# A change to a kernel

A Trainium2 kernel in Tile for eight cores. Each change is traced through the code before it is run; then its result is given, and at the end why.

## The inputs

From the reference program:

~~~python
kernel_name = 'mk_flamingo_gated_d1_seqx_r4_8085e8'
~~~

The reference program's inputs, by name, type and shape, before any split over the cores:

~~~text
x: bfloat16 [32, 100, 512]
ctx_1024: bfloat16 [32, 361, 256]
g_xattn: bfloat16 [1]
g_ffn: bfloat16 [1]
L0_xattn_Wq: bfloat16 [512, 2048]
L0_xattn_Wk: bfloat16 [256, 2048]
L0_xattn_Wv: bfloat16 [256, 2048]
L0_xattn_Wo: bfloat16 [2048, 512]
L0_xattn_gq: bfloat16 [128]
L0_xattn_gk: bfloat16 [128]
L0_ffn_w_gate: bfloat16 [2048, 512]
L0_ffn_w_up: bfloat16 [2048, 512]
L0_ffn_w_down: bfloat16 [512, 2048]
~~~

## The kernel

This version passes the check below.

~~~python
import heapq
import math
import concourse.bass as bass
import concourse.tile as tile
from concourse import mybir
from concourse.masks import make_identity
F32 = mybir.dt.float32
BF16 = mybir.dt.bfloat16
ACT = mybir.ActivationFunctionType
ALU = mybir.AluOpType
AX = mybir.AxisListType
ALL = ("core_a", "core_b", "hbm")
GROUPS = [list(range(8))]
MAGIC = 12582912.0
SHIFT, BOUND = 50.0, 120.0
NB, S, SKV, DIM, CD, H, D, FF = 4, 100, 361, 512, 256, 16, 128, 2048
CH = [(0, 128), (128, 128), (256, 105)]
NBUF = {"k": 2, "s": 2, "a": 2, "m": 1, "w": 1}
def input_shard_spec():
    return {
        "x": (ALL, None, None),
        "ctx_1024": (ALL, None, None),
        "L0_ffn_w_gate": (ALL, None),
        "L0_ffn_w_up": (ALL, None),
        "L0_ffn_w_down": (None, ALL),
    }
def kernel(tc: tile.TileContext, ins: dict, outs: list) -> None:
    nc = tc.nc
    V, A, P, T, SY = nc.vector, nc.scalar, nc.gpsimd, nc.tensor, nc.sync
    x, ctx = ins["x"], ins["ctx_1024"]
    out = outs[0]
    with tc.sbuf_pool(name="pp", bufs=1) as pp, tc.psum_pool(name="psum", bufs=1) as ps:
        wpool = tc.sbuf_pool(name="wp", bufs=1)
        wp = wpool.__enter__()
        def bank(tag, shape, dt=F32):
            return ps.tile(shape, dt, tag=tag, name="ps_" + tag, bufs=NBUF[tag])
        A.preload_act_table_set("natural_log_exp_and_others")
        x_sb = pp.tile([S, NB, DIM], BF16, name="x_sb")
        wo = pp.tile([128, H, DIM], BF16, name="wo")
        gat = pp.tile([128, 8, 3072], BF16, name="gat")
        loc = wp.tile([128, 3072], BF16, name="loc")
        wq = pp.tile([128, 4, H * D], BF16, name="wq")
        wk = pp.tile([128, 2, H * D], BF16, name="wk")
        wv = pp.tile([128, 2, H * D], BF16, name="wv")
        ctxn = pp.tile([128, NB, 3, CD], BF16, name="ctxn")
        ctxTs = {}
        xnT = pp.tile([128, 4, NB, S], BF16, name="xnT")
        g2 = pp.tile([128, 2], BF16, name="g2")
        gs = pp.tile([128, 1], F32, name="gs")
        gg = pp.tile([128, 2], BF16, name="gg")
        tgx = pp.tile([128, 2], F32, name="tgx")
        ws = pp.tile([128, 3], F32, name="ws")
        idq = pp.tile([S, S], F32, name="idq")
        idq3 = pp.tile([S, S], F32, name="idq3")
        cst = pp.tile([128, 4], F32, name="cst")
        wgn = wp.tile([128, 2, DIM], BF16, name="wgn")
        wun = wp.tile([128, 2, DIM], BF16, name="wun")
        wdn = wp.tile([128, 4, 256], BF16, name="wdn")
        dens = pp.tile([S, 16, 4], F32, name="dens")
        gsf = pp.tile([128, 1], F32, name="gsf")
        gb = pp.tile([128, 1], F32, name="gb")
        bad = pp.tile([128, 1], F32, name="bad")
        okc = pp.tile([S, 8, 1], F32, name="okc")
        flag = pp.tile([1, 1], mybir.dt.int32, name="flag")
        mcx = pp.tile([S, NB], F32, name="mcx")
        x1 = pp.tile([S, NB, DIM], F32, name="x1")
        identf = pp.tile([128, 128], F32, name="identf")
        identb = pp.tile([128, 128], BF16, name="identb")
        make_identity(nc, identb[:])
        V.tensor_copy(identf[:], identb[:])
        wqv = ins["L0_xattn_Wq"][:, :].rearrange("(c p) n -> p c n", p=128)
        wkv = ins["L0_xattn_Wk"][:, :].rearrange("(c p) n -> p c n", p=128)
        wvv = ins["L0_xattn_Wv"][:, :].rearrange("(c p) n -> p c n", p=128)
        def ld_ctx(b, e):
            e.dma_start(out=ctxn[:, b, 0:2, :], in_=ctx[b, 0:256, :].rearrange("(j p) c -> p j c", p=128))
            e.dma_start(out=ctxn[0:105, b, 2, :], in_=ctx[b, 256:361, :])
        def ld_w(t, v, g):
            SY.dma_start(out=t[:, :, g * 512:(g + 1) * 512], in_=v[:, :, g * 512:(g + 1) * 512])
        A.dma_start(out=x_sb[:, 0, :], in_=x[0, :, :])
        ld_ctx(0, SY)
        ld_w(wk, wkv, 0)
        ld_w(wq, wqv, 0)
        P.dma_start(out=g2[:, 0:1], in_=ins["L0_xattn_gq"][:].rearrange("(p o) -> p o", o=1))
        P.dma_start(out=g2[:, 1:2], in_=ins["L0_xattn_gk"][:].rearrange("(p o) -> p o", o=1))
        P.dma_start(out=gg[:, 0:1], in_=ins["g_xattn"][:].rearrange("(p o) -> p o", p=1).broadcast_to([128, 1]))
        P.dma_start(out=gg[:, 1:2], in_=ins["g_ffn"][:].rearrange("(p o) -> p o", p=1).broadcast_to([128, 1]))
        ld_w(wk, wkv, 1)
        ld_w(wq, wqv, 1)
        SY.dma_start(out=x_sb[:, 1:4, :], in_=x[1:4, :, :].rearrange("b s d -> s b d"))
        ld_w(wv, wvv, 0)
        SY.dma_start(out=wgn[:], in_=ins["L0_ffn_w_gate"][:, :].rearrange("(j p) c -> p j c", p=128))
        SY.dma_start(out=wun[:], in_=ins["L0_ffn_w_up"][:, :].rearrange("(j p) c -> p j c", p=128))
        SY.dma_start(out=wdn[:], in_=ins["L0_ffn_w_down"][:, :].rearrange("(j p) c -> p j c", p=128))
        for g in range(2, 4):
            ld_w(wk, wkv, g)
            ld_w(wq, wqv, g)
            ld_w(wv, wvv, g - 1)
        ld_w(wv, wvv, 3)
        for b in range(1, NB):
            ld_ctx(b, SY)
        SY.dma_start(out=wo[:], in_=ins["L0_xattn_Wo"][:, :].rearrange("(h p) n -> p h n", p=128))
        onesb = pp.tile([128, 1], BF16, name="onesb")
        V.memset(onesb[:], 1.0)
        onesf = pp.tile([128, 128], F32, name="onesf")
        V.memset(onesf[:], 1.0 / (FF * DIM))
        magic = pp.tile([128, 1], F32, name="magic")
        V.memset(magic[:], MAGIC)
        kqs = []
        for i in range(6):
            t = pp.tile([128, 384], BF16, name=f"kq{i}")
            V.memset(t[:, SKV:384], 0.0)
            kqs.append(t)
        cur = [0]
        def cp(dst, src, e):
            if e == "x":
                e = "v" if cur[0] in hot else "a"
            if e == "a":
                A.activation(dst, src, ACT.Copy)
            else:
                V.tensor_copy(dst, src)
        hot = set()
        def rsqrt(dst, src, scale):
            A.activation(dst, src, ACT.Ln, scale=scale, bias=1e-5)
            A.activation(dst, dst, ACT.Exp, scale=-0.5)
        def ln1(b):
            st = pp.tile([S, 6], F32, name="st", bufs=2)
            mv = pp.tile([S, 2], F32, name="mv", bufs=2)
            rs = pp.tile([S, 1], F32, name="rs", bufs=2)
            V.bn_stats(st[:], x_sb[:, b, :])
            V.bn_aggr(mv[:], st[:])
            yield 0.3 if b == 0 else 1
            rsqrt(rs[:], mv[:, 1:2], 1.0)
            yield 0.4 if b == 0 else 1
            xn = pp.tile([S, DIM], BF16, name="xn", bufs=2)
            V.tensor_scalar(xn[:], x_sb[:, b, :], mv[:, 0:1], rs[:], op0=ALU.subtract, op1=ALU.mult)
            yield 0.4 if b == 0 else 1.7
            pt = bank("s", [128, 4, S], BF16)
            for c in range(4):
                T.transpose(pt[:, c, :], xn[:, c * 128:(c + 1) * 128], identb[:S, :S])
            A.activation(xnT[:, :, b, :], pt[:], ACT.Copy)
        def ctx_t(b):
            pt = bank("s", [128, 2, 384], BF16)
            for c in range(2):
                for (o, n) in CH:
                    T.transpose(pt[:, c, o:o + n], ctxn[:n, b, o // 128, c * 128:(c + 1) * 128], identb[:n, :n])
            ctxTs[b] = pp.tile([128, 2, 384], BF16, name="ctxT", bufs=2)
            cp(ctxTs[b][:, :, 0:SKV], pt[:, :, 0:SKV], "v" if b else "a")
        def bcast(dst, col, n=S):
            T.matmul(dst, col.broadcast_to([n, 128]), identb[:n, :n], start=True, stop=True)
        part = pp.tile([128, 3, 2], F32, name="part")
        parts = pp.tile([128, 8, 6], F32, name="parts")
        thr = pp.tile([128, 6], F32, name="thr")
        def wabs():
            for i, w in enumerate((wgn, wun, wdn)):
                for hf in range(2):
                    jk = wp.tile([128, 512], BF16, name="jk", bufs=1)
                    src = w[:].rearrange("p a b -> p (a b)")[:, hf * 512:(hf + 1) * 512]
                    if hf == 0:
                        A.activation(jk[:], src, ACT.Abs, accum_out=part[:, i, hf:hf + 1])
                    else:
                        V.tensor_reduce(part[:, i, hf:hf + 1], src, axis=AX.X, op=ALU.add, apply_absolute_value=True)
                    yield 0.5
            with tc.collective(replica_groups=GROUPS, shared_outs=[parts[:]], sems=1) as cc:
                (recv,) = cc.sems
                inc = cc.remote_dma_broadcast_einops(parts[:], part[:].rearrange("p f h -> p (f h)"), remote_sem=recv, repeat="R p f -> S p R f")
                cc.wait_inc(recv, inc, acquire=[parts[:]])
        def wquant():
            tot = pp.tile([128, 3], F32, name="tot")
            V.tensor_reduce(tot[:], parts[:].rearrange("p r (f h) -> p f r h", h=2), axis=AX.XY, op=ALU.add)
            pm = bank("w", [128, 3])
            T.matmul(pm[:], onesf[:], tot[:], start=True, stop=True)
            yield 0.3
            V.tensor_scalar(ws[:], pm[:], 1e-5, None, op0=ALU.max)
            V.tensor_scalar(thr[:, 0:3], ws[:], 0.5, None, op0=ALU.mult)
            V.tensor_scalar(thr[:, 3:6], ws[:], -0.5, None, op0=ALU.mult)
            V.tensor_scalar(cst[:, 0:1], ws[:, 0:1], 0.15, -1.0, op0=ALU.min, op1=ALU.mult)
            V.scalar_tensor_tensor(bad[:], ws[:, 0:1], 0.15, bad[:], op0=ALU.is_gt, op1=ALU.max)
            V.tensor_tensor(cst[:, 1:2], ws[:, 0:1], ws[:, 1:2], op=ALU.mult)
            V.tensor_scalar(cst[:, 2:3], ws[:, 2:3], 1.0 / 127.0, None, op0=ALU.mult)
            V.tensor_scalar(idq[:], identf[:S, :S], cst[:S, 1:2], 127.0, op0=ALU.mult, op1=ALU.mult)
            V.tensor_scalar(idq3[:], identf[:S, :S], ws[:S, 1:2], 127.0, op0=ALU.mult, op1=ALU.mult)
        def wquant_v(i, half):
            w = (wgn, wun, wdn)[i]
            if i < 2:
                src = w[:, half, :].rearrange("p (d e) -> p d e", d=4)
            else:
                src = w[:, :, half * 128:(half + 1) * 128]
            lo = wp.tile([128, 4, 128], BF16, name="lo", bufs=2)
            wt = wp.tile([128, 4, 128], BF16, name="wt", bufs=3)
            V.tensor_scalar(lo[:], src, thr[:, 3 + i:4 + i], None, op0=ALU.is_lt)
            V.scalar_tensor_tensor(wt[:], src, thr[:, i:i + 1], lo[:], op0=ALU.is_gt, op1=ALU.subtract)
            yield 1.1
            pt = bank("s", [128, 4, 128], BF16)
            for d in range(4):
                T.transpose(pt[:, d, :], wt[:, d, :], identb[:])
            if i < 2:
                dst = loc[:, i * 1024:(i + 1) * 1024].rearrange("p (d e) -> p d e", d=4)[:, :, half * 128:(half + 1) * 128]
            else:
                dst = loc[:, 2048 + half * 512:2048 + (half + 1) * 512].rearrange("p (d e) -> p d e", d=4)
            cp(dst, pt[:], "av"[half])
        def wgather():
            with tc.collective(replica_groups=GROUPS, shared_outs=[gat[:]], sems=1) as cc:
                (recv,) = cc.sems
                inc = cc.remote_dma_broadcast_einops(gat[:], loc[:], remote_sem=recv, repeat="R p f -> S p R f")
                cc.wait_inc(recv, inc, acquire=[gat[:]])
        U = [{} for _ in range(16)]
        oTs = {}
        def q_mm(u):
            b, g = u // 4, u % 4
            pq = bank("a", [128, 4, S])
            for hl in range(4):
                h = g * 4 + hl
                for c in range(4):
                    T.matmul(pq[:, hl, :], wq[:, c, h * D:(h + 1) * D], xnT[:, c, b, :], start=c == 0, stop=c == 3)
            qb = pp.tile([128, 4, S], BF16, name="qb", bufs=3)
            cp(qb[:], pq[:], "a")
            U[u]["qb"] = qb
            yield 1.2
            q2 = pp.tile([128, 4, S], BF16, name="q2", bufs=2)
            V.tensor_tensor(q2[:], qb[:], qb[:], op=ALU.mult)
            U[u]["qb"], U[u]["q2"] = qb, q2
        def norms(u):
            m = U[u]["m"]
            for hl in range(4):
                T.matmul(m[:S, 12 + hl:13 + hl], U[u]["q2"][:, hl, :], onesb[:], start=True, stop=True)
            rk = pp.tile([128, 12], F32, name="rk", bufs=3)
            rf = pp.tile([S, 4], F32, name="rf", bufs=2)
            rq = pp.tile([S, 4], BF16, name="rq", bufs=2)
            A.activation(rf[:], m[:S, 12:16], ACT.Ln, scale=1.0 / D, bias=1e-5)
            A.activation(rk[:], m[:, 0:12], ACT.Ln, scale=1.0 / D, bias=1e-5)
            A.activation(rq[:], rf[:], ACT.Exp, scale=-0.5)
            A.activation(rk[:], rk[:], ACT.Exp, scale=-0.5)
            U[u]["rk"], U[u]["rq"] = rk, rq
        def q_norm(u, gs=gs):
            qb, rq = U[u]["qb"], U[u]["rq"]
            pb = bank("a", [128, 4, S])
            for hl in range(4):
                bcast(pb[:, hl, :], rq[:, hl:hl + 1])
            qn = pp.tile([128, 4, S], BF16, name="qn", bufs=2)
            V.scalar_tensor_tensor(qn[:], qb[:], gs[:], pb[:], op0=ALU.mult, op1=ALU.mult)
            U[u]["qn"] = qn
        def k_mm(u, hl):
            b, g = u // 4, u % 4
            h = g * 4 + hl
            if hl == 0:
                U[u]["kts"], U[u]["kqs"] = [], []
                U[u]["m"] = bank("m", [128, 20])
            pk = bank("k", [128, SKV])
            for c in range(2):
                T.matmul(pk[:], wk[:, c, h * D:(h + 1) * D], ctxTs[b][:, c, 0:SKV], start=c == 0, stop=c == 1)
            kt = pp.tile([128, SKV], BF16, name="kt", bufs=13)
            V.tensor_copy(kt[:], pk[:])
            kq = kqs[(u * 4 + hl) % 6]
            if hl == 0:
                A.activation(kq[:, 0:SKV], pk[:], ACT.Square)
            else:
                e = V if hl == 3 and cur[0] not in hot else P
                e.tensor_tensor(kq[:, 0:SKV], kt[:], kt[:], op=ALU.mult)
            U[u]["kts"].append(kt)
            U[u]["kqs"].append(kq)
        def k_ss(u, hl):
            for j in range(3):
                T.matmul(U[u]["m"][:, hl * 3 + j:hl * 3 + j + 1], U[u]["kqs"][hl][:, j * 128:(j + 1) * 128], onesb[:], start=True, stop=True)
        def score(u, hl, safe=False):
            kts, rk, qn = U[u]["kts"], U[u]["rk"], U[u]["qn"]
            if hl == 0:
                U[u]["pT"] = pp.tile([128, 3, 4, S], BF16, name="pT", bufs=2)
            pT = U[u]["pT"]
            sc = bank("s", [128, 3, S])
            for j, (o, n) in enumerate(CH):
                T.matmul(sc[:n, j, :], kts[hl][:, o:o + n], qn[:, hl, :], start=True, stop=True)
            if safe:
                sf = fp.tile([128, 4, S], F32, name="hs", bufs=2)
                pr = bank("w", [S, SKV])
                for j, (o, n) in enumerate(CH):
                    V.tensor_scalar(sf[:n, j, :], sc[:n, j, :], rk[:n, hl * 3 + j:hl * 3 + j + 1], None, op0=ALU.mult)
                    T.transpose(pr[:, o:o + n], sf[:n, j, :], identf[:n, :n])
                top = fp.tile([S, 1], F32, name="top", bufs=2)
                V.tensor_reduce(top[:], pr[:], axis=AX.X, op=ALU.max)
                pb = bank("w", [128, S])
                T.matmul(pb[:], top[:].broadcast_to([S, 128]), identf[:S, :S], start=True, stop=True)
                for j, (o, n) in enumerate(CH):
                    V.tensor_tensor(sf[:n, j, :], sf[:n, j, :], pb[:n, :], op=ALU.subtract)
                    A.activation(pT[:n, j, hl, :], sf[:n, j, :], ACT.Exp)
                return
            for j, (o, n) in enumerate(CH):
                A.activation(pT[:n, j, hl, :], sc[:n, j, :], ACT.Exp, scale=rk[:n, hl * 3 + j:hl * 3 + j + 1], bias=-SHIFT)
        def den(u):
            pT = U[u]["pT"]
            sm = pp.tile([128, 4, S], BF16, name="sm", bufs=2)
            e = P if u < 15 else V
            e.tensor_tensor(sm[:], pT[:, 0], pT[:, 1], op=ALU.add)
            e.tensor_tensor(sm[0:105], sm[0:105], pT[0:105, 2], op=ALU.add)
            U[u]["sm"] = sm
        def den_mm(u):
            sm = U[u]["sm"]
            m = U[u + 3].get("m") if u + 3 < 16 else None
            if m is None:
                m = bank("m", [128, 20])
            for hl in range(4):
                T.matmul(m[:S, 16 + hl:17 + hl], sm[:, hl, :], onesb[:], start=True, stop=True)
            V.tensor_scalar(dens[:, u, :], m[:S, 16:20], 1e-35, None, op0=ALU.max)
            rd = pp.tile([S, 4], BF16, name="rd", bufs=2)
            with nc.allow_low_precision("bf16 multiplier of a bf16 matmul"):
                V.reciprocal(rd[:], dens[:, u, :])
            U[u]["rd"] = rd
        def check_range():
            ok = pp.tile([S, 64], F32, name="ok")
            okn = pp.tile([S, 1], F32, name="okn")
            V.tensor_scalar(ok[:], dens[:].rearrange("p u h -> p (u h)"), 1e-30, None, op0=ALU.is_ge)
            V.tensor_reduce(okn[:], ok[:], axis=AX.X, op=ALU.add)
            with tc.collective(replica_groups=GROUPS, shared_outs=[okc[:]], sems=1) as cc:
                (recv,) = cc.sems
                inc = cc.remote_dma_broadcast_einops(okc[:], okn[:], remote_sem=recv, repeat="R p f -> S p R f")
                cc.wait_inc(recv, inc, acquire=[okc[:]])
            yield 3
            pf = bank("m", [1, 8])
            T.matmul(pf[:], onesf[:S, 0:1], okc[:, :, 0], start=True, stop=True)
            cnt = pp.tile([1, 1], F32, name="cnt")
            V.tensor_reduce(cnt[:], pf[:], axis=AX.X, op=ALU.add)
            V.scalar_tensor_tensor(flag[:], cnt[:], (8 * S * 64 - 0.5) / (FF * DIM), bad[0:1, :], op0=ALU.is_lt, op1=ALU.max)
        def pv(u, c):
            b, pT = u // 4, U[u]["pT"]
            if c == 0:
                U[u]["am"] = pp.tile([128, 2, 4, S], BF16, name="am", bufs=2)
            pa = bank("a", [128, 4, S])
            for j, (o, n) in enumerate(CH):
                T.matmul(pa[:], ctxn[:n, b, j, c * 128:(c + 1) * 128], pT[:n, j, :, :], start=j == 0, stop=j == 2)
            cp(U[u]["am"][:, c], pa[:], "x" if c == 0 else "a")
        def den_b(u):
            pb = bank("a", [128, 4, S])
            for hl in range(4):
                bcast(pb[:, hl, :], U[u]["rd"][:, hl:hl + 1])
            rb = pp.tile([128, 4, S], BF16, name="rb", bufs=2)
            A.activation(rb[:], pb[:], ACT.Copy)
            U[u]["rb"] = rb
        def o_mm(u):
            b, g = u // 4, u % 4
            po = bank("a", [128, 4, S])
            for hl in range(4):
                h = g * 4 + hl
                for c in range(2):
                    T.matmul(po[:, hl, :], wv[:, c, h * D:(h + 1) * D], U[u]["am"][:, c, hl, :], start=c == 0, stop=c == 1)
            if g == 0:
                oTs[b] = pp.tile([128, H, S], BF16, name="oT", bufs=2)
            V.tensor_tensor(oTs[b][:, g * 4:g * 4 + 4, :], po[:], U[u]["rb"][:], op=ALU.mult)
        F = [{} for _ in range(NB)]
        def wo_mm(b, i):
            if i == 0:
                F[b]["pw"] = bank("w", [S, DIM])
            pw = F[b]["pw"]
            for h in range(4 * i, 4 * i + 4):
                T.matmul(pw[:], oTs[b][:, h, :], wo[:, h, :], start=h == 0, stop=h == H - 1)
        def ln2(b):
            dl = (1.25, 1, 0.8, 0.5) if b < 3 else (0.55, 0.6, 0.4, 0)
            pw = F[b]["pw"]
            V.scalar_tensor_tensor(x1[:, b, :], pw[:], tgx[:S, 0:1], x_sb[:, b, :], op0=ALU.mult, op1=ALU.add)
            st = pp.tile([S, 6], F32, name="st2", bufs=2)
            mv = pp.tile([S, 2], F32, name="mv2", bufs=2)
            rs = pp.tile([S, 1], F32, name="rs2", bufs=2)
            V.bn_stats(st[:], x1[:, b, :])
            V.bn_aggr(mv[:], st[:])
            yield dl[0]
            rsqrt(rs[:], mv[:, 1:2], 1.0)
            y = fp.tile([S, DIM], F32, name="y", bufs=2)
            V.tensor_scalar(y[:], x1[:, b, :], mv[:, 0:1], None, op0=ALU.subtract)
            mx = pp.tile([S, 1], F32, name="mx", bufs=2)
            V.tensor_reduce(mx[:], y[:], axis=AX.X, op=ALU.max, apply_absolute_value=True)
            yield dl[1]
            V.tensor_scalar(mcx[:, b:b + 1], mx[:], rs[:], 1e-5, op0=ALU.mult, op1=ALU.max)
            r = pp.tile([S, 1], F32, name="r", bufs=2)
            V.reciprocal(r[:], mcx[:, b:b + 1])
            V.tensor_scalar(r[:], r[:], 127.0, rs[:], op0=ALU.mult, op1=ALU.mult)
            yield dl[3]
            yf = y
            A.activation(yf[:], y[:], ACT.Identity, scale=r[:], bias=magic[:S])
            yield dl[2]
            xq = fp.tile([S, DIM], BF16, name="xq", bufs=2)
            V.tensor_scalar(xq[:], yf[:], MAGIC + 127.0, MAGIC, op0=ALU.min, op1=ALU.subtract)
            V.tensor_scalar(xq[:], xq[:], mcx[:, b:b + 1], 1.0 / 127.0, op0=ALU.mult, op1=ALU.mult)
            F[b]["xq"] = xq
        def xq_t(b):
            xq = F[b]["xq"]
            px = bank("s", [128, 4, S], BF16)
            for c in range(4):
                T.transpose(px[:, c, :], xq[:, c * 128:(c + 1) * 128], identb[:S, :S])
            xqT = fp.tile([128, 4, S], BF16, name="xqT", bufs=2)
            A.activation(xqT[:], px[:], ACT.Copy)
            F[b]["xqT"] = xqT
            F[b]["ht"] = fp.tile([128, 16, S], F32, name="ht", bufs=2)
            F[b]["m4"] = fp.tile([128, 4, S], F32, name="m4", bufs=2)
        def gate_up(b, f0, tag, silu):
            xqT, ht = F[b]["xqT"], F[b]["ht"]
            pg = bank(tag, [128, 2, 2, S])
            for w in range(2):
                for i in range(2):
                    for d in range(4):
                        o = w * 1024 + d * 256 + i * 128
                        T.matmul(pg[:, w, i, :], gat[:, f0 // 2, o:o + 128], xqT[:, d, :], start=d == 0, stop=d == 3)
            sg = fp.tile([128, 2, S], F32, name="sg", bufs=3)
            if silu:
                A.activation(sg[:], pg[:, 0], ACT.Silu, scale=ws[:, 0:1])
                yield 0.25
                V.tensor_tensor(ht[:, f0:f0 + 2, :], sg[:], pg[:, 1], op=ALU.mult)
                yield 0.3
            else:
                up = fp.tile([128, 2, S], F32, name="up", bufs=3)
                cp(up[:], pg[:, 1], "av"[f0 // 2 % 2] if b < 2 else "a")
                A.activation(sg[:], pg[:, 0], ACT.Exp, scale=cst[:, 0:1])
                yield 0.4
                V.tensor_tensor(up[:], up[:], pg[:, 0], op=ALU.mult)
                A.activation(sg[:], sg[:], ACT.Ln, bias=1.0)
                yield 0.15
                A.activation(sg[:], sg[:], ACT.Exp, scale=-1.0)
                yield 0.3
                V.tensor_tensor(ht[:, f0:f0 + 2, :], sg[:], up[:], op=ALU.mult)
                yield 0.6
            m4 = F[b]["m4"]
            if f0 in (2, 6, 10):
                V.tensor_reduce(m4[:, f0 // 4, :], ht[:, f0 - 2:f0 + 2, :].rearrange("p f t -> p t f"), axis=AX.X, op=ALU.max, apply_absolute_value=True)
            if f0 == 12:
                V.tensor_reduce(m4[:, 3, :], ht[:, 12:14, :].rearrange("p f t -> p t f"), axis=AX.X, op=ALU.max, apply_absolute_value=True)
                V.tensor_tensor(m4[:, 0:2, :], m4[:, 0:2, :], m4[:, 2:4, :], op=ALU.max)
                V.tensor_tensor(m4[:, 0, :], m4[:, 0, :], m4[:, 1, :], op=ALU.max)
            if f0 == 14:
                V.tensor_reduce(m4[:, 2, :], ht[:, 14:16, :].rearrange("p f t -> p t f"), axis=AX.X, op=ALU.max, apply_absolute_value=True)
        def quant(b, full=False):
            pt = bank("s", [S, 2, 128])
            T.transpose(pt[:, 0, :], F[b]["m4"][:, 0, :], identf[:])
            T.transpose(pt[:, 1, :], F[b]["m4"][:, 2, :], identf[:])
            mh = pp.tile([S, 1], F32, name="mh", bufs=2)
            wsc = ws[:S, 1:2] if full else cst[:S, 1:2]
            V.tensor_reduce(mh[:], pt[:], axis=AX.XY, op=ALU.max)
            V.tensor_scalar(mh[:], mh[:], wsc, 1e-5, op0=ALU.mult, op1=ALU.max)
            rr = pp.tile([S, 1], F32, name="rr", bufs=2)
            V.reciprocal(rr[:], mh[:])
            F[b]["rr"], F[b]["mh"] = rr, mh
        def quant_b(b, dl=1.0, full=False):
            ht, mh = F[b]["ht"], F[b]["mh"]
            pb = bank("s", [128, 1, S])
            T.matmul(pb[:, 0, :], F[b]["rr"][:].broadcast_to([S, 128]), (idq3 if full else idq)[:], start=True, stop=True)
            so = pp.tile([S, 1], F32, name="so", bufs=2)
            V.tensor_scalar(so[:], mh[:], cst[:S, 2:3], tgx[:S, 1:2], op0=ALU.mult, op1=ALU.mult)
            F[b]["so"] = so
            rb = pb
            hq = fp.tile([128, 16, S], BF16, name="hq", bufs=1)
            F[b]["hq"] = hq
            for f in range(0, 16, 4):
                yield dl
                hs = fp.tile([128, 4, S], F32, name="hs", bufs=2)
                V.tensor_tensor(hs[:], ht[:, f:f + 4, :], rb[:].broadcast_to([128, 4, S]), op=ALU.mult)
                V.tensor_scalar(hq[:, f:f + 4, :], hs[:], MAGIC, MAGIC, op0=ALU.add, op1=ALU.subtract)
        def down(b, i):
            if i == 0:
                F[b]["po"] = bank("w", [S, DIM])
            po, hq = F[b]["po"], F[b]["hq"]
            for f in range(4 * i, 4 * i + 4):
                o = 2048 + (f % 2) * 512
                T.matmul(po[:], hq[:, f, :], gat[:, f // 2, o:o + 512], start=f == 0, stop=f == 15)
        def out_b(b):
            po, so = F[b]["po"], F[b]["so"]
            ob = fp.tile([S, DIM], BF16, name="ob", bufs=2)
            V.scalar_tensor_tensor(ob[:], po[:], so[:], x1[:, b, :], op0=ALU.mult, op1=ALU.add)
            F[b]["ob"] = ob
        def send(b):
            ob = F[b]["ob"]
            ev = fp.tile([S, 8, DIM], BF16, name="ev", bufs=1)
            with tc.collective(replica_groups=GROUPS, shared_outs=[ev[:]], sems=1) as cc:
                (recv,) = cc.sems
                inc = cc.remote_dma_broadcast_einops(ev[:], ob[:], remote_sem=recv, repeat="R p f -> S p R f")
                cc.wait_inc(recv, inc, acquire=[ev[:]])
            SY.dma_start(out=out[:, :, :].rearrange("(r b) s d -> b s r d", r=8)[b], in_=ev[:])
        ET = mybir.EngineType
        fp, fpool = None, []
        plan, plan_n = [], []
        def at(t, *fs):
            for f in fs:
                heapq.heappush(plan, (t, len(plan_n), f))
                plan_n.append(0)
        def run():
            while plan:
                t, _, f = heapq.heappop(plan)
                cur[0] = math.floor(t)
                g = f() if callable(f) else f
                if g is not None:
                    d = next(g, None)
                    if d is not None:
                        at(t + d, g)
        def open_fp():
            nonlocal fp
            wpool.__exit__(None, None, None)
            fpool.append(tc.sbuf_pool(name="fp", bufs=1, reuse_waits="tile"))
            fp = fpool[0].__enter__()
        for u in range(16):
            t = 4 * u
            for hl in range(4):
                at(t + hl, lambda u=u, hl=hl: score(u, hl))
                at(t - 8 + hl + 0.2, lambda u=u, hl=hl: k_mm(u, hl))
                at(t - 6 + hl + 0.8, lambda u=u, hl=hl: k_ss(u, hl))
            at(t - 8 + 0.5 if u else -4.5, lambda u=u: q_mm(u))
            at(t - 3 + 0.85, lambda u=u: norms(u))
            at(t - 2 + 0.5, lambda u=u: q_norm(u))
            o = (3.9, 5.5, 6.1, 6.25, 8.1, 9.1) if u < 15 else (4.5, 4.55, 4.85, 5, 5.45, 5.6)
            at(t + o[0], lambda u=u: den(u))
            at(t + o[1], lambda u=u: pv(u, 0))
            at(t + o[2], lambda u=u: pv(u, 1))
            at(t + o[3], lambda u=u: den_mm(u))
            at(t + o[4], lambda u=u: den_b(u))
            at(t + o[5], lambda u=u: o_mm(u))
        for b in range(1, NB):
            at(16 * b - 13.9, lambda b=b: ln1(b))
            at(16 * b - 11, lambda b=b: ctx_t(b))
        at(-8.5, lambda: ctx_t(0))
        at(-8.4, lambda: ln1(0))
        at(-4, lambda: scalars())
        at(-1.5, wabs)
        at(6, wquant)
        for i in range(6):
            at(6.4 + i, lambda i=i: wquant_v(i // 2, i % 2))
        at(13.3, wgather)
        def scalars():
            V.scalar_tensor_tensor(gsf[:], g2[:, 0:1], 1.0 / math.sqrt(D), g2[:, 1:2], op0=ALU.mult, op1=ALU.mult)
            yield 0.3
            pg = bank("w", [128, 128])
            T.matmul(pg[:], gsf[:].broadcast_to([128, 128]), identf[:], start=True, stop=True)
            yield 0.3
            V.tensor_reduce(gb[:], pg[:], axis=AX.X, op=ALU.max, apply_absolute_value=True)
            V.tensor_scalar(bad[:], gb[:], 1.03 * D, BOUND, op0=ALU.mult, op1=ALU.is_gt)
            V.tensor_scalar(gb[:], gb[:], 1.03 * D / BOUND, 1.0, op0=ALU.mult, op1=ALU.max)
            V.reciprocal(gb[:], gb[:])
            V.tensor_scalar(gs[:], gsf[:], gb[:], None, op0=ALU.mult)
            V.tensor_scalar(tgx[:], gg[:], 40.0, None, op0=ALU.min)
            A.activation(tgx[:], tgx[:], ACT.Exp, scale=2.0)
            V.tensor_scalar(tgx[:], tgx[:], 1.0, None, op0=ALU.add)
            V.reciprocal(tgx[:], tgx[:])
            V.tensor_scalar(tgx[:], tgx[:], -2.0, 1.0, op0=ALU.mult, op1=ALU.add)
        def plan_ffn(b, wo_t, ln_t, gate_t, tags, quant_t, qb_t, down_t, dq=1.0):
            for i in range(4):
                at(wo_t[i], lambda i=i: wo_mm(b, i))
            at(wo_t[3] + 0.05, lambda: ln2(b))
            at(ln_t, lambda: xq_t(b))
            for i in range(8):
                at(gate_t[i], lambda i=i: gate_up(b, 2 * i, tags[i % len(tags)], b == 3))
                hot.update((int(gate_t[i]), int(gate_t[i]) + 1))
            at(quant_t, lambda: quant(b, b == 3))
            at(qb_t, lambda: quant_b(b, dq, b == 3))
            for i in range(4):
                at(down_t[i], lambda i=i: down(b, i))
            at(down_t[3] + 0.1, lambda: out_b(b))
            at(down_t[3] + 1.4, lambda: send(b))
        R = range
        for b in range(2):
            B0 = 16 * b + 22.3
            plan_ffn(b, [B0 + i for i in R(4)], B0 + 8, [B0 + 9 + i for i in R(8)], "kwkwkwkk", B0 + 18.6, B0 + 20, [B0 + 22 + i for i in R(4)], 0.8)
        plan_ffn(2, [54.3 + i for i in R(4)], 61.3, [61.6 + 0.42 * i for i in R(8)], "k", 66.15, 66.6, [67.4, 67.8, 68.2, 68.6], 0.38)
        plan_ffn(3, [64.01, 64.2, 65.5, 66.35], 69.3, [69.6 + 0.41 * i for i in R(8)], "ksa", 73.1, 73.6, [74.5, 74.9, 75.3, 75.7], 0.38)
        at(71.5, check_range)
        at(14, open_fp)
        with tc.manual_schedule(engines={ET.PE, ET.Activation, ET.DVE}):
            run()
            redo = nc.values_load(flag[0:1, 0:1], min_val=0, max_val=1)
        fpool[0].__exit__(None, None, None)
        def now(f, *a):
            for _ in f(*a) or ():
                pass
        with tc.If(redo != 0):
            with tc.sbuf_pool(name="fp2", bufs=1) as fp:
                cur[0] = -1
                for b in range(NB):
                    now(ctx_t, b)
                    for u in range(4 * b, 4 * b + 4):
                        for v in range(u, 16):
                            U[v].clear()
                        now(q_mm, u)
                        for hl in range(4):
                            now(k_mm, u, hl)
                        for hl in range(4):
                            now(k_ss, u, hl)
                        now(norms, u)
                        now(q_norm, u, gsf)
                        for hl in range(4):
                            now(score, u, hl, True)
                        now(den, u)
                        now(den_mm, u)
                        for c in range(2):
                            now(pv, u, c)
                        now(den_b, u)
                        now(o_mm, u)
                    for i in range(4):
                        now(wo_mm, b, i)
                    now(ln2, b)
                    now(xq_t, b)
                    for i in range(8):
                        now(gate_up, b, 2 * i, "k", True)
                    now(quant, b, True)
                    now(quant_b, b, 0, True)
                    for i in range(4):
                        now(down, b, i)
                    now(out_b, b)
                    now(send, b)
~~~

## The check

Each version is built for the chip and then run in the instruction-level simulator with its race detector on. The run must end, and the outputs must be finite and agree with the reference within bounds. A version can fail by a data race, a semaphore race, a deadlock, NaN or inf, wrong values, a read of memory that it has not written, or a refusal by the build. The simulator fills memory that was never written with NaN and refuses most reads of bytes that still belong to an earlier tile. Tile gives a tile its slot at its first write; tiles of one tag take their slots in the order in which the code first writes them, while other ready work may be reordered; a deadlock over slots is found when the kernel is built. The race detector takes semaphore waits and drains, with what follows from them, as order. Queue order serves between TensorE's matmuls and transposes, except in the row-tile case below; on another engine it does not order a compute instruction's write after an earlier compute instruction's read, whatever the distance. It also counts as data races, when nothing orders them, two engines on one PSUM bank and 32-partition quadrant, reads included; two matmuls from different row tiles of one tiling mode into one bank and quadrant; and two Pool instructions in which different Q7 cores both read or both write the same 16 partitions, the cores being counted from each operand's start partition. A wait on an engine's compute instruction covers its earlier compute instructions. Most reads of SBUF or PSUM bytes last written under another tensor's name are refused, padding included.

## Change 1, to the kernel above

~~~diff
--- before.py
+++ after.py
@@ -76,29 +76,32 @@
             e.dma_start(out=ctxn[0:105, b, 2, :], in_=ctx[b, 256:361, :])
         def ld_w(t, v, g):
             SY.dma_start(out=t[:, :, g * 512:(g + 1) * 512], in_=v[:, :, g * 512:(g + 1) * 512])
+        ld_ctx(0, SY)
         A.dma_start(out=x_sb[:, 0, :], in_=x[0, :, :])
-        ld_ctx(0, SY)
         ld_w(wk, wkv, 0)
         ld_w(wq, wqv, 0)
-        P.dma_start(out=g2[:, 0:1], in_=ins["L0_xattn_gq"][:].rearrange("(p o) -> p o", o=1))
-        P.dma_start(out=g2[:, 1:2], in_=ins["L0_xattn_gk"][:].rearrange("(p o) -> p o", o=1))
-        P.dma_start(out=gg[:, 0:1], in_=ins["g_xattn"][:].rearrange("(p o) -> p o", p=1).broadcast_to([128, 1]))
-        P.dma_start(out=gg[:, 1:2], in_=ins["g_ffn"][:].rearrange("(p o) -> p o", p=1).broadcast_to([128, 1]))
+        A.dma_start(out=g2[:, 0:1], in_=ins["L0_xattn_gq"][:].rearrange("(p o) -> p o", o=1))
+        A.dma_start(out=g2[:, 1:2], in_=ins["L0_xattn_gk"][:].rearrange("(p o) -> p o", o=1))
         ld_w(wk, wkv, 1)
         ld_w(wq, wqv, 1)
-        SY.dma_start(out=x_sb[:, 1:4, :], in_=x[1:4, :, :].rearrange("b s d -> s b d"))
         ld_w(wv, wvv, 0)
-        SY.dma_start(out=wgn[:], in_=ins["L0_ffn_w_gate"][:, :].rearrange("(j p) c -> p j c", p=128))
-        SY.dma_start(out=wun[:], in_=ins["L0_ffn_w_up"][:, :].rearrange("(j p) c -> p j c", p=128))
-        SY.dma_start(out=wdn[:], in_=ins["L0_ffn_w_down"][:, :].rearrange("(j p) c -> p j c", p=128))
         for g in range(2, 4):
             ld_w(wk, wkv, g)
             ld_w(wq, wqv, g)
             ld_w(wv, wvv, g - 1)
+        SY.dma_start(out=x_sb[:, 1:4, :], in_=x[1:4, :, :].rearrange("b s d -> s b d"))
+        ld_ctx(1, SY)
         ld_w(wv, wvv, 3)
-        for b in range(1, NB):
+        SY.dma_start(out=wgn[:], in_=ins["L0_ffn_w_gate"][:, :].rearrange("(j p) c -> p j c", p=128))
+        SY.dma_start(out=wun[:], in_=ins["L0_ffn_w_up"][:, :].rearrange("(j p) c -> p j c", p=128))
+        SY.dma_start(out=wdn[:], in_=ins["L0_ffn_w_down"][:, :].rearrange("(j p) c -> p j c", p=128))
+        for b in range(2, NB):
             ld_ctx(b, SY)
+        P.dma_start(out=gg[:, 0:1], in_=ins["g_xattn"][:].rearrange("(p o) -> p o", p=1).broadcast_to([128, 1]))
+        P.dma_start(out=gg[:, 1:2], in_=ins["g_ffn"][:].rearrange("(p o) -> p o", p=1).broadcast_to([128, 1]))
         SY.dma_start(out=wo[:], in_=ins["L0_xattn_Wo"][:, :].rearrange("(h p) n -> p h n", p=128))
+        zero = wp.tile([128, 384], BF16, name="zero")
+        V.memset(zero[:], 0.0)
         onesb = pp.tile([128, 1], BF16, name="onesb")
         V.memset(onesb[:], 1.0)
         onesf = pp.tile([128, 128], F32, name="onesf")
@@ -111,6 +114,10 @@
             V.memset(t[:, SKV:384], 0.0)
             kqs.append(t)
         cur = [0]
+        def warm(n, cols=384):
+            pd = bank("w", [128, 384])
+            for _ in range(n):
+                T.matmul(pd[:, :cols], zero[:, 0:128], zero[:, :cols], start=True, stop=True)
         def cp(dst, src, e):
             if e == "x":
                 e = "v" if cur[0] in hot else "a"
@@ -128,12 +135,12 @@
             rs = pp.tile([S, 1], F32, name="rs", bufs=2)
             V.bn_stats(st[:], x_sb[:, b, :])
             V.bn_aggr(mv[:], st[:])
-            yield 0.3 if b == 0 else 1
+            yield 0.2 if b == 0 else 1
             rsqrt(rs[:], mv[:, 1:2], 1.0)
-            yield 0.4 if b == 0 else 1
+            yield 0.2 if b == 0 else 1
             xn = pp.tile([S, DIM], BF16, name="xn", bufs=2)
             V.tensor_scalar(xn[:], x_sb[:, b, :], mv[:, 0:1], rs[:], op0=ALU.subtract, op1=ALU.mult)
-            yield 0.4 if b == 0 else 1.7
+            yield 1.5 if b == 0 else 1.7
             pt = bank("s", [128, 4, S], BF16)
             for c in range(4):
                 T.transpose(pt[:, c, :], xn[:, c * 128:(c + 1) * 128], identb[:S, :S])
@@ -189,7 +196,7 @@
             wt = wp.tile([128, 4, 128], BF16, name="wt", bufs=3)
             V.tensor_scalar(lo[:], src, thr[:, 3 + i:4 + i], None, op0=ALU.is_lt)
             V.scalar_tensor_tensor(wt[:], src, thr[:, i:i + 1], lo[:], op0=ALU.is_gt, op1=ALU.subtract)
-            yield 1.1
+            yield 1.6
             pt = bank("s", [128, 4, 128], BF16)
             for d in range(4):
                 T.transpose(pt[:, d, :], wt[:, d, :], identb[:])
@@ -215,7 +222,7 @@
             qb = pp.tile([128, 4, S], BF16, name="qb", bufs=3)
             cp(qb[:], pq[:], "a")
             U[u]["qb"] = qb
-            yield 1.2
+            yield 1.2 if u else 0.3
             q2 = pp.tile([128, 4, S], BF16, name="q2", bufs=2)
             V.tensor_tensor(q2[:], qb[:], qb[:], op=ALU.mult)
             U[u]["qb"], U[u]["q2"] = qb, q2
@@ -249,15 +256,22 @@
             for c in range(2):
                 T.matmul(pk[:], wk[:, c, h * D:(h + 1) * D], ctxTs[b][:, c, 0:SKV], start=c == 0, stop=c == 1)
             kt = pp.tile([128, SKV], BF16, name="kt", bufs=13)
-            V.tensor_copy(kt[:], pk[:])
             kq = kqs[(u * 4 + hl) % 6]
-            if hl == 0:
+            U[u]["kts"].append(kt)
+            U[u]["kqs"].append(kq)
+            cp(kt[:], pk[:], "va"[hl % 2] if u < 2 else "v")
+            if u < 2:
+                if hl == 3:
+                    A.activation(kq[:, 0:SKV], kt[:], ACT.Square)
+                else:
+                    e = P if hl == 1 else V
+                    e.tensor_tensor(kq[:, 0:SKV], kt[:], kt[:], op=ALU.mult)
+            elif hl == 0:
+                yield 0.35
                 A.activation(kq[:, 0:SKV], pk[:], ACT.Square)
             else:
                 e = V if hl == 3 and cur[0] not in hot else P
                 e.tensor_tensor(kq[:, 0:SKV], kt[:], kt[:], op=ALU.mult)
-            U[u]["kts"].append(kt)
-            U[u]["kqs"].append(kq)
         def k_ss(u, hl):
             for j in range(3):
                 T.matmul(U[u]["m"][:, hl * 3 + j:hl * 3 + j + 1], U[u]["kqs"][hl][:, j * 128:(j + 1) * 128], onesb[:], start=True, stop=True)
@@ -495,11 +509,11 @@
             t = 4 * u
             for hl in range(4):
                 at(t + hl, lambda u=u, hl=hl: score(u, hl))
-                at(t - 8 + hl + 0.2, lambda u=u, hl=hl: k_mm(u, hl))
-                at(t - 6 + hl + 0.8, lambda u=u, hl=hl: k_ss(u, hl))
-            at(t - 8 + 0.5 if u else -4.5, lambda u=u: q_mm(u))
-            at(t - 3 + 0.85, lambda u=u: norms(u))
-            at(t - 2 + 0.5, lambda u=u: q_norm(u))
+                at((-8.3, -6)[u] + 0.3 * hl if u < 2 else t - 8 + hl + 0.2, lambda u=u, hl=hl: k_mm(u, hl))
+                at((-6.6, -4)[u] + 0.1 * hl if u < 2 else t - 6 + hl + 0.8, lambda u=u, hl=hl: k_ss(u, hl))
+            at((-6.25, -3.5)[u] if u < 2 else t - 5.2 if u < 4 else t - 7.5, lambda u=u: q_mm(u))
+            at(t - 3 + 0.85 if u else -5.5, lambda u=u: norms(u))
+            at(t - 2 + 0.5 if u else -5, lambda u=u: q_norm(u))
             o = (3.9, 5.5, 6.1, 6.25, 8.1, 9.1) if u < 15 else (4.5, 4.55, 4.85, 5, 5.45, 5.6)
             at(t + o[0], lambda u=u: den(u))
             at(t + o[1], lambda u=u: pv(u, 0))
@@ -508,16 +522,19 @@
             at(t + o[4], lambda u=u: den_b(u))
             at(t + o[5], lambda u=u: o_mm(u))
         for b in range(1, NB):
-            at(16 * b - 13.9, lambda b=b: ln1(b))
-            at(16 * b - 11, lambda b=b: ctx_t(b))
-        at(-8.5, lambda: ctx_t(0))
-        at(-8.4, lambda: ln1(0))
-        at(-4, lambda: scalars())
-        at(-1.5, wabs)
-        at(6, wquant)
+            at(16 * b - (13.9 if b > 1 else 10.4), lambda b=b: ln1(b))
+            at(16 * b - (11 if b > 1 else 9.8), lambda b=b: ctx_t(b))
+        at(-9.5, lambda: warm(8))
+        at(-9, lambda: ctx_t(0))
+        at(-8.9, lambda: ln1(0))
+        at(-6.95, lambda: warm(3))
+        at(-5.52, lambda: warm(2))
+        at(-7.2, lambda: scalars())
+        at(7.5, wabs)
+        at(13, wquant)
         for i in range(6):
-            at(6.4 + i, lambda i=i: wquant_v(i // 2, i % 2))
-        at(13.3, wgather)
+            at(13.4 + 0.8 * i, lambda i=i: wquant_v(i // 2, i % 2))
+        at(20.2, wgather)
         def scalars():
             V.scalar_tensor_tensor(gsf[:], g2[:, 0:1], 1.0 / math.sqrt(D), g2[:, 1:2], op0=ALU.mult, op1=ALU.mult)
             yield 0.3
@@ -529,6 +546,7 @@
             V.tensor_scalar(gb[:], gb[:], 1.03 * D / BOUND, 1.0, op0=ALU.mult, op1=ALU.max)
             V.reciprocal(gb[:], gb[:])
             V.tensor_scalar(gs[:], gsf[:], gb[:], None, op0=ALU.mult)
+            yield 17
             V.tensor_scalar(tgx[:], gg[:], 40.0, None, op0=ALU.min)
             A.activation(tgx[:], tgx[:], ACT.Exp, scale=2.0)
             V.tensor_scalar(tgx[:], tgx[:], 1.0, None, op0=ALU.add)
@@ -555,7 +573,7 @@
         plan_ffn(2, [54.3 + i for i in R(4)], 61.3, [61.6 + 0.42 * i for i in R(8)], "k", 66.15, 66.6, [67.4, 67.8, 68.2, 68.6], 0.38)
         plan_ffn(3, [64.01, 64.2, 65.5, 66.35], 69.3, [69.6 + 0.41 * i for i in R(8)], "ksa", 73.1, 73.6, [74.5, 74.9, 75.3, 75.7], 0.38)
         at(71.5, check_range)
-        at(14, open_fp)
+        at(20.6, open_fp)
         with tc.manual_schedule(engines={ET.PE, ET.Activation, ET.DVE}):
             run()
             redo = nc.values_load(flag[0:1, 0:1], min_val=0, max_val=1)
~~~

### Trace

1. Hunks in order.
 - Loads: `ld_ctx(0, SY)` moves ahead of the x load. The `g2` loads move from the Pool queue to the Activation queue. `x_sb[:, 1:4, :]`, `wgn`/`wun`/`wdn`, `gg` and the contexts come later. `zero` [128, 384] BF16 (768 bytes per partition) is added in `wp`.
 - `warm` is added: matmuls of `zero` into PSUM tag "w" (1 buffer).
 - `ln1`: yields for b = 0 become 0.2, 0.2, 1.5; for b > 0 they stay 1, 1, 1.7.
 - `wquant_v`: its yield becomes 1.6. `q_mm`: its yield is 0.3 for u = 0.
 - `k_mm`: becomes a generator; units 0 and 1 use other engines; for u >= 2 the Square of head 0 comes 0.35 later. It touches tags "k" and `kt`, and `kqs`.
 - Plan: new times for `k_mm`, `k_ss`, `q_mm`, `norms`, `q_norm`, `ln1(0)`, `ln1(1)`, `ctx_t(0)`, `ctx_t(1)`, `scalars`, `wabs`, `wquant`, `wquant_v`, `wgather`, `open_fp`. `scalars` gains `yield 17`.

2. Loads. `run()` is called after every load line, so each destination has its writer earlier in the code. `g2` keeps its shape and both views, and an Activation-queue DMA from DRAM to SBUF is a plain copy. `gg` is read in `scalars` only. This hunk closes on placement in the code.

3. `warm`. Who writes `zero`? `V.memset(zero[:], 0.0)` precedes `run()`. The output is [128, 384] F32, 1536 bytes, within one 2 KiB bank. Both operands are BF16 in SBUF, and each matmul is `start=True, stop=True`. Can tag "w" with one buffer lock? `warm(8)` is at -9.5 and `warm(3)` at -6.95. `scalars` starts at -7.2, writes its "w" tile at -6.9 and reads it at -6.6. `warm(2)` is at -5.52. `pd` has no reader, so it holds nothing back; the `scalars` tile is read before -5.52. This closes on those times.

4. `k_mm` as a generator. `at` receives a lambda that returns a generator, and `run` calls `next(g, None)`, so the body runs up to the yield; `now` iterates to the end. `U[u]["kts"].append(kt)` now comes before the copy, but `score` reads it much later. The Pool engine reads only `kt` in SBUF, never `pk`. Legal.

5. Tag "k", two buffers, with the delayed Square. Unit 10, head 0: its matmul is at 32.2 and its Square at 32.55. Neighbours are `gate_up` at 31.3 (its last `pg` read at 31.7), `k_mm` at 33.2 and `gate_up` at 33.3. The 33.2 tile takes the slot of 31.3, and the 33.3 tile takes that of 32.2, whose last read was emitted at 32.55. Near the "kk" end, 37.3 takes the slot of 36.2 (Square at 36.55). No first write waits on a later-emitted read.

6. `kqs`, six fixed buffers. Unit 0 uses 0 to 3, read by `k_ss` at -6.6 to -6.3. Unit 1 uses 4, 5, 0, 1, written from -6 to -5.1 and read from -4 to -3.7. Unit 2 head 0 uses buffer 2, squared at 0.55 and read at 2.8. Unit 3 uses 0, 1, 2, 3 from 4.2; buffer 2 at 6.2 follows its read at 2.8. Closed.

7. Tag "m", one buffer. `U[1]["m"]` is created at -6, before `norms(0)` at -5.5 reads unit 0's tile. Is unit 0's tile lost? The slot goes at the first write, which is `k_ss(1, 0)` at -4, after -5.5. `norms(1)` at 1.85 precedes `k_ss(2, 0)` at 2.8. `norms(2)` at 5.85 precedes `den_mm(0)` at 6.25, which first writes unit 3's tile. Closed.

8. Unit 0 operands. `ctx_t(0)` at -9 precedes `k_mm(0, 0)` at -8.3. `ln1(0)` ends at -8.9 + 0.2 + 0.2 + 1.5 = -7.0, before `q_mm(0)` at -6.25. `q2` is at -5.95, before `norms(0)` at -5.5. `gs` comes at -6.6, before `q_norm(0)` at -5.

9. `qb` (3 buffers) and `q2` (2). `q_mm` runs at -6.25, -3.5, 2.8, 6.8, 8.5, 12.5. `q_norm` runs at -5, 2.5, 6.5, 10.5. The fourth `qb` at 6.8 needs unit 0's read at -5; the fifth at 8.5 needs unit 1's at 2.5. `q2` of unit 5 at 13.7 needs unit 3's read at 9.85. Slots close.

10. Are the contents that `q_mm` reads ready for batch 1? Unit 4 has b = 1 and t = 16, so `t - 7.5` gives 8.5. It executes `T.matmul(pq[:, hl, :], wq[...], xnT[:, c, b, :], ...)` for c = 0..3, reading `xnT[:, :, 1, :]`. The only writer of that slice is the last line of `ln1(1)`, `A.activation(xnT[:, :, b, :], pt[:], ACT.Copy)`. `ln1(1)` starts at 16 - 10.4 = 5.6. Its b > 0 yields are 1, 1 and 1.7, so it resumes at 6.6, 7.6 and 9.3. The write is emitted at 9.3, after the read at 8.5. In the earlier version the start was 2.1 and the write came at 5.8.

11. Could anything reverse that order? `run()` pops the heap by time, so the matmuls of `q_mm(4)` are traced at 8.5. Dependencies follow the traced accesses, so the later copy becomes a write after that read and has to wait for it. No earlier line touches slice 1: `ln1(0)` writes slice 0 only. `xnT` is one `pp` tile, written slice by slice, and nothing clears it. The matmuls therefore read bytes that were never written, on every schedule.

12. Other batches. `ln1(2)` starts at 18.1 and writes at 21.8; `q_mm(8)` is at 24.5. `ln1(3)` writes at 37.8; `q_mm(12)` is at 40.5. Unit 5 at 12.5 follows 9.3. `ctx_t(1)` at 6.2 precedes `k_mm(4, 0)` at 8.2. Only unit 4 is hit.

13. FFN weights. `wabs` from 7.5 reaches its collective near 10.5; `wquant` is at 13. The last `wquant_v` starts at 17.4 and fills `loc` at 19.0, before `wgather` at 20.2 and `open_fp` at 20.6. The first `fp` tile comes after 25. `tgx` is filled at 10.4, long before `ln2`. `bad` at -6.6 precedes its use at 13.3. These close.

14. Weighing. The only fault found is the read of `xnT[:, :, 1, :]` by unit 4 before its writer, certain on every schedule. The bytes hold the simulator's NaN fill, so NaN would also flow into `qb`, `q2` and the scores, but the read of unwritten memory comes first. The forecast is a failure by a read of never-written memory, with NaN as the other name under which it might be reported.

Verdict before the run: it reads memory that it has not written, or goes out of bounds (chance of passing: 4 in 100).

### Result

The version read memory that it had not written, or went out of bounds.

~~~text
concourse.bass_interp.WorkerFailure: Worker process crashed during simulation: 1 (exit code 1), 2 (exit code 1), 3 (exit code 1), 4 (exit code 1), 5 (exit code 1), 6 (exit code 1), 7 (exit code 1), 8 (exit code 1)
Worker 1 raised RuntimeError: Attempt to read data for sbuf tensor xnT_112 (id: 14) accessed memory that's uninitialized
(The other workers' errors are in this exception's `raised`, and on stderr.)
~~~

## Trying a fix

Steps 10 and 11 found this: the message's `xnT_112` is the `xnT` tile, whose batch 1 slice `q_mm(4)` reads at 8.5, before `ln1(1)` writes it at 9.3. The start `10.4` must grow; moving `ln1(1)` keeps the new projection times.

~~~diff
--- before.py
+++ after.py
@@ -523,5 +523,5 @@
             at(t + o[5], lambda u=u: o_mm(u))
         for b in range(1, NB):
-            at(16 * b - (13.9 if b > 1 else 10.4), lambda b=b: ln1(b))
+            at(16 * b - (13.9 if b > 1 else 11.4), lambda b=b: ln1(b))
             at(16 * b - (11 if b > 1 else 9.8), lambda b=b: ctx_t(b))
         at(-9.5, lambda: warm(8))
~~~

`ln1(1)` now starts at 4.6 and its later parts run at 5.6, 6.6 and 8.3, so the slice is written before `q_mm(4)` at 8.5. Its small tiles have two buffers used only by batch 0 before, and its "s" bank is written and read in one call, so no slot cycle arises. The remaining risk is a second fault that the crash hid; the other planned times show none. Chance of passing: 89 in 100.

The patched version passed the check.

The pass confirms that the `xnT` fault is gone and that it hid no second failure. It does not prove each other hunk alone, and the patched version was not run on a chip. The patch cures: the write is traced at 8.3. It gives up 1.0 of the delay of `ln1(1)`. "The start `10.4` must grow" is false: 10.4 is the offset subtracted from 16, the start is 5.6 and the patch makes it earlier, and `q_mm(4)` could instead move past 9.3.

## Why change 1 failed

The deciding rule comes from the code and the result: the `heapq` times fix the traced order, and a read depends only on writes traced before it. In the original kernel `ln1(1)` started at 2.1 and wrote at 5.8, ahead of the same read. A chip would be harmed too (not run): the matmuls would use whatever SBUF held, giving wrong queries for unit 4, and nothing in the main pass rewrites them.

The trace in hindsight. The forecast was right, by the right cause. Steps 10 and 11 decided it, and both hold.

Step 1 is false at "and the contexts come later": `ld_ctx(1, SY)` moves up, ahead of `ld_w(wv, wvv, 3)` and the FFN weights, while contexts 2 and 3 still follow both, as before. Nothing later in the trace rests on it.

The patched version keeps every other hunk of change 1, so its pass supports what steps 3 to 9, 12 and 13 closed, taken together and for the simulator only.

To carry over. When a change shifts start times in a plan that fixes trace order, add up each generator's yields to its final write and compare that with the earliest planned reader of the same slice, for every batch.
